# A change to a kernel

A Trainium2 kernel in raw Bass. Each change is traced through the code before it is run; then its result is given, and at the end why.

## The inputs

The reference program's inputs, by name, type and shape:

~~~text
x: float32 [8, 256, 512]
ctx_2048: float32 [8, 256, 512]
mask_Bx1x2048_fk1: float32 [8, 1, 512]
L0_attn_Wq: float32 [512, 512]
L0_attn_Wk: float32 [512, 512]
L0_attn_Wv: float32 [512, 512]
L0_attn_Wu: float32 [512, 512]
L0_attn_Wo: float32 [512, 512]
L0_xattn_Wq: float32 [256, 256]
L0_xattn_bq: float32 [256]
L0_xattn_Wk: float32 [256, 256]
L0_xattn_bk: float32 [256]
L0_xattn_Wv: float32 [256, 256]
L0_xattn_bv: float32 [256]
L0_ffn_router_weight: float32 [16, 512]
L0_ffn_router_bias: float32 [16]
L0_ffn_gate_up_proj: float32 [16, 512, 1024]
L0_ffn_gate_up_proj_bias: float32 [16, 1024]
L0_ffn_down_proj: float32 [16, 512, 512]
L0_ffn_down_proj_bias: float32 [16, 512]
~~~

## The kernel

This version passes the check below. Parts that the changes do not touch are left out, as marked.

~~~python
from contextlib import ExitStack
import concourse.bass as bass
from concourse import mybir
F32 = mybir.dt.float32
F32R = mybir.dt.float32r
BF16 = mybir.dt.bfloat16
I32 = mybir.dt.int32
U32 = mybir.dt.uint32
ALU = mybir.AluOpType
ACT = mybir.ActivationFunctionType
AX = mybir.AxisListType
P = 128
B, L, D = 8, 256, 512
TOK = B * L
NT = TOK // P
KC = D // P
LN_EPS = 1e-5
SPLITS = ((0, 0), (0, 1), (1, 0))
# ... lines 19 to 22 left out
def wait_apart(engine, registers, constant, *waits):
    values = []
    for (_, value), register in zip(waits, registers):
        if not isinstance(value, int):
            engine.reg_mov(register, value)
            value = register
        values.append(value)
    engine.wait_ge(*constant)
    for (semaphore, _), value in zip(waits, values):
        engine.wait_ge(semaphore, value)
def linear_attention(nc, A, x1):
    H, DH = 16, 32
    INV_SCALE = DH ** -0.5
    NG, TPG = 4, 4
    GT = TPG * P
    WQ, WK, WV, WU, WO = range(5)
    with ExitStack() as ctx:
        def sb(name, shape, dt=F32):
            return ctx.enter_context(nc.sbuf_tensor(name, shape, dt))
        def sem(name):
            return ctx.enter_context(nc.semaphore(name))
# ... lines 44 to 54 left out
        ident = sb("ident1", [P, P])
# ... lines 56 to 66 left out
        def bank(name):
            return ctx.enter_context(nc.psum_tensor(name, [P, D], F32))
        ps_q0, ps_k, ps_v, ps_u = bank("ps_q0"), bank("ps_k"), bank("ps_v"), bank("ps_u")
        ps_kv, ps_o, ps_t, ps_w = bank("ps_kv"), bank("ps_o"), bank("ps_t"), bank("ps_w")
        q_banks = [ps_k, ps_v, ps_u, ps_q0]
        w_loaded = [sem("w_loaded_even"), sem("w_loaded_odd")]
# ... lines 73 to 76 left out
        xT_hi = sem("xT_hi")
        xT_lo = sem("xT_lo")
# ... lines 79 to 81 left out
        k_kept, v_kept, u_kept = sem("k_kept"), sem("v_kept"), sem("u_kept")
# ... lines 83 to 86 left out
        y_made, y_added, y_stats, y_moments, y_rstd, x1_made = (
            sem("y_made"), sem("y_added"), sem("y_stats"), sem("y_moments"), sem("y_rstd"), sem("x1_made"))
# ... lines 89 to 107 left out
        def _(pool):
# ... lines 109 to 125 left out
            def gate(t, slot):
# ... lines 127 to 253 left out
        def _(dve):
            held = spare_registers(dve, "held1", 1)
# ... lines 256 to 331 left out
        def _(pe):
            def q_block(g, m, first):
# ... lines 334 to 340 left out
                for wi, xi in SPLITS:
                    for c in range(KC):
                        mm = nc.tensor.matmul(q_banks[m][:], w_split[:, WQ, wi, c, m * P:(m + 1) * P],
# ... lines 344 to 346 left out
            def project(g, i, w, first):
# ... lines 348 to 358 left out
                for wi, xi in SPLITS:
                    for c in range(KC):
                        mm = nc.tensor.matmul(out[:], xT_split[:, xi, c, i * P:(i + 1) * P],
# ... lines 362 to 364 left out
            def kv(b, slot):
# ... lines 366 to 369 left out
                for c in range(KC):
                    for i in range(2):
                        mm = nc.tensor.matmul(ps_kv[:, c * P:(c + 1) * P], k_sb[:, slot + i, c * P:(c + 1) * P],
                                              v_sb[:, slot + i, c * P:(c + 1) * P], start=(i == 0), stop=(i == 1))
                mm.then_inc(kv_made, 1)
            def attend(g, i, o_bank, first):
# ... lines 376 to 386 left out
                for c in range(KC):
                    mm = nc.tensor.matmul(o_bank[:, c * P:(c + 1) * P], qT[:, c, i * P:(i + 1) * P],
                                          kv_sb[:, c, :], start=True, stop=True)
                mm.then_inc(o_made, 1)
            def transpose_o(t):
# ... lines 392 to 394 left out
                for c in range(KC):
                    mm = nc.tensor.transpose(ps_t[:, c * P:(c + 1) * P], o_sb[:, c * P:(c + 1) * P], ident[:])
                mm.then_inc(t_made, 1)
            def project_out(t):
# ... lines 399 to 404 left out
                for wi, oi in SPLITS:
                    for c in range(KC):
                        mm = nc.tensor.matmul(ps_w[:], oT_split[:, oi, c, :], w_split[:, WO, wi, c, :],
# ... lines 408 to 453 left out
def cross_attention(nc, A, S, x):
    H, DH, C, T = 16, 16, 2 * P, D
    NQ, HQ, NC = 4, 4, T // P
    PENALTY = 4e6
    ROWS_A, ROWS_B = 6 * DH + 9, 6 * DH + 12
# ... lines 459 to 461 left out
    with ExitStack() as ctx:
        def sb(name, shape, dt=F32):
            return ctx.enter_context(nc.sbuf_tensor(name, shape, dt))
        def sem(name):
            return ctx.enter_context(nc.semaphore(name))
# ... lines 467 to 471 left out
        ident = sb("ident2", [P, P])
# ... lines 473 to 500 left out
        ps_a = [ctx.enter_context(nc.psum_tensor(f"ps_a{i}", [P, 2, T], F32)) for i in range(2)]
        ps_b = [ctx.enter_context(nc.psum_tensor(f"ps_b{i}", [P, T], F32)) for i in range(2)]
        ps_pv = ctx.enter_context(nc.psum_tensor("ps_pv", [P, T], F32))
        ps_misc = ctx.enter_context(nc.psum_tensor("ps_misc", [P, T], F32))
# ... lines 505 to 531 left out
        def _(sp):
            held = spare_registers(sp, "held2", 1)
            def wait(semaphore, value):
# ... lines 535 to 550 left out
            def load_stack(b, q, first):
# ... lines 552 to 554 left out
                for qk, stack in ((0, q_stack), (1, k_stack)):
# ... lines 556 to 558 left out
                    for n in (3, 2, 1):
                        dst = stack[at_row:at_row + n * DH, heads, :].rearrange("r h t -> r (h t)")
# ... lines 561 to 604 left out
            for r, i in enumerate((0, 1, 2, 3, 3, 3, 4, 4, 5)):
                if r == 0:
                    wait(rows_made, 6)
                sp.dma_start(S["rows_q"][:, r, :], row_parts[:, i, :]).then_inc(rows_stored, 16)
            for r, i in enumerate((6, 6, 6, 0, 1, 2, 0, 1, 0, 6, 6, 6)):
                sp.dma_start(S["rows_k"][:, r, :], row_parts[:, i, :]).then_inc(rows_stored, 16)
            wait(rows_stored, 16 * 21)
            for i in range(4):
                store_parts(0, i)
            wait(v_staged, 2)
# ... lines 615 to 646 left out
            def inputs_after(b):
                wait(v_staged, 2 * b + 4)
# ... lines 649 to 662 left out
            wait(x2_stored, 16 * B)
        @block.gpsimd
        def _(pool):
# ... lines 666 to 668 left out
            def split(b, i):
                k, s = 4 * b + i, i % 2
                pool.wait_ge(part1, k + 1)
                nc.gpsimd.tensor_tensor(rest[:, s], full[:, s], parts[:, s, 0], ALU.subtract).then_inc(rest1, 1)
                pool.wait_ge(part2, k + 1)
                nc.gpsimd.tensor_tensor(parts[:, s, 2], rest[:, s], parts[:, s, 1], ALU.subtract).then_inc(part3, 1)
            def finish_heads(b):
                pool.wait_ge(out_loaded, 80 * b + 80)
                nc.gpsimd.tensor_tensor(inv_sb[:], inv_sb[:], mask_out[:].unsqueeze(1).to_broadcast([P, 2, T]),
                                        ALU.mult).then_inc(attn_scaled, 1)
                pool.wait_ge(attn_scaled, b + 1)
                nc.gpsimd.tensor_tensor(num_sb[:], num_sb[:], inv_sb[:], ALU.mult).then_inc(attn_masked, 1)
# ... lines 681 to 703 left out
        def _(act):
# ... lines 705 to 712 left out
            def keep_o(b, q, first):
# ... lines 714 to 716 left out
                nc.scalar.activation(o_sb[:, q % 2], ps_pv[:], ACT.Copy).then_inc(o_kept, 1)
# ... lines 718 to 730 left out
        def _(dve):
            held = spare_registers(dve, "held2", 1)
            def row_split(src, j, k):
                nc.vector.tensor_copy(row_parts[:, j], src[:]).then_inc(mask_step, 1)
                dve.wait_ge(mask_step, k + 1)
                nc.vector.tensor_tensor(rest_rows[:], src[:], row_parts[:, j], ALU.subtract).then_inc(mask_step, 1)
# ... lines 737 to 739 left out
                nc.vector.tensor_tensor(row_parts[:, j + 2], rest_rows[:], row_parts[:, j + 1],
                                        ALU.subtract).then_inc(rows_made, 1)
            dve.wait_ge(consts_loaded, 96)
            nc.vector.memset(row_parts[:, 6], 1.0).then_inc(rows_made, 1)
            nc.vector.tensor_scalar(pen_rows[:], m_rows[:], -1.0, PENALTY, ALU.add, ALU.mult).then_inc(mask_step, 1)
# ... lines 745 to 756 left out
            def keep_max(m):
                dve.wait_ge(misc_made, m + 1)
                nc.vector.tensor_scalar(neg_max[:], ps_misc[0:HQ * NC, 0:P], -1.0, None, ALU.mult).then_inc(misc_kept, 1)
            def cut_max(k, m, first=False):
# ... lines 761 to 765 left out
                nc.vector.tensor_tensor(neg_rest[:], neg_max[:], neg_parts[:, 0], ALU.subtract).then_inc(max_step, 1)
# ... lines 767 to 769 left out
                nc.vector.tensor_tensor(neg_parts[:, 2], neg_rest[:], neg_parts[:, 1],
                                        ALU.subtract).then_inc(max_ready, 1)
            def keep_qk(b, i, m, first=False):
# ... lines 773 to 778 left out
                nc.vector.scalar_tensor_tensor(full[:, s], ps_misc[:], bias_qk[:, s, i // 2:i // 2 + 1], mask_in[:],
                                               ALU.add, ALU.mult).then_inc(misc_kept, 1)
# ... lines 781 to 787 left out
            def stage_v(b, i, m, first=False):
# ... lines 789 to 795 left out
                nc.vector.tensor_copy(mask_now[:, 2 * i:2 * i + 2],
                                      mask_col[:, bass.ds(b, 1), 2 * i:2 * i + 2].squeeze(1)).then_inc(v_staged, 1)
            def fill_v(b, first=False):
# ... lines 799 to 801 left out
                for c in range(NC):
                    nc.vector.tensor_scalar(v_aug[:, c, :, 0:DH], v_stage[:, c].rearrange("p (h d) -> p h d", h=H),
                                            mask_now[:, c:c + 1], None, ALU.mult).then_inc(v_filled, 1)
# ... lines 805 to 807 left out
            def moments(b):
                dve.wait_ge(attn_masked, b + 1)
                nc.vector.tensor_tensor(num_sb[:], num_sb[:], x[:, bass.ds(2 * b, 2), :], ALU.add).then_inc(y_added, 1)
# ... lines 811 to 813 left out
                wait_apart(dve, held, (consts_set, 2), (y_stats, 4 * b + 2))
# ... lines 815 to 817 left out
                nc.vector.tensor_scalar(mean_var[:, :, 1], mean_var[:, :, 1], LN_EPS, None, ALU.add).then_inc(
# ... lines 819 to 877 left out
        def _(pe):
            def scores_max(k, b, q, c, i, first=False):
# ... lines 880 to 883 left out
                for j in range(2):
                    h = HQ * q + 2 * i + j
                    mm = nc.tensor.matmul(ps_a[i][:, j], q_stack[0:ROWS_A, h, c * P:(c + 1) * P],
                                          k_stack[0:ROWS_A, h, :], start=True, stop=True)
                mm.then_inc(a_made[i], 1)
# ... lines 889 to 897 left out
            def values(b, q, c, first):
# ... lines 899 to 905 left out
                for g in range(HQ):
                    mm = nc.tensor.matmul(ps_pv[32 * g:32 * g + 32, :], v_aug[:, c, HQ * q + g, :],
                                          probs[:, c % 2, g], start=(c == 0), stop=(c == NC - 1))
                mm.then_inc(pv_made, 1)
# ... lines 910 to 912 left out
            def project_qk(b, i, m, first=False):
# ... lines 914 to 917 left out
                for c in range(2):
                    rhs = ctx_sb[:, c] if s else x[:, bass.ds(2 * b + c, 1), :].squeeze(1)
                    mm = nc.tensor.matmul(ps_misc[:], w2[:, s, c, o * P:(o + 1) * P], rhs,
                                          start=(c == 0), stop=(c == 1))
                mm.then_inc(misc_made, 1)
            def project_v(b, i, m):
                free_misc(m, False)
                for j in range(2):
                    sc = 2 * i + j
                    for c in range(2):
                        mm = nc.tensor.matmul(ps_misc[:, j * C:(j + 1) * C], ctx_sb[:, c, sc * P:(sc + 1) * P],
                                              w2[:, 2, c, :], start=(c == 0), stop=(c == 1))
                mm.then_inc(misc_made, 1)
            def transpose_max(m, par, k):
# ... lines 932 to 934 left out
                nc.tensor.transpose(ps_misc[0:HQ * NC, 0:P], row_max[:, par].rearrange("p h c -> p (h c)"),
                                    ident[:]).then_inc(misc_made, 1)
# ... lines 937 to 972 left out
                            if s in (1, 2, 5, 6):
                                i = (1, 2, 5, 6).index(s)
                                project_qk(b + 1, i, m + (1, 2, 4, 5)[i])
                            elif s in (9, 10):
                                project_v(b + 1, s - 9, m + s - 2)
            batch(0, True, False)
            with pe.Fori(1, B - 1) as b:
                batch(b, False, False)
# ... lines 981 to 990 stand in the diff
        def sem(name):
            return ctx.enter_context(nc.semaphore(name))
        rw = sb("rw", [P, KC, E_])
        rb = sb("rb", [P, E_])
        ident = sb("ident3", [P, P])
        before = sb("before", [P, P])
        ones = sb("ones3", [P, P])
        iota_p = sb("iota_p", [P, 1])
        iota_f = sb("iota_f", [P, P])
        xT = sb("xT3", [P, 2, KC, P])
# ... lines 1001 to 1012 stand in the diff
        n_tiles = sb("n_tiles", [P, E_])
# ... lines 1014 to 1025 stand in the diff
        payload = sb("payload", [P, 2, K_TOP, 2, TILES])
        empty = sb("empty", [P, TILES])
# ... lines 1028 to 1035 stand in the diff
        ps_s = ctx.enter_context(nc.psum_tensor("ps_s", [P, D], F32))
        loaded, set_ = sem("loaded3"), sem("set3")
        x_turned, x_kept, logit_made = sem("x_turned"), sem("x_kept"), sem("logit_made")
        step = sem("route_step")
        gap_made, exp_made = sem("gap_made"), sem("exp_made")
        sel_made, rank_made = sem("sel_made"), sem("rank_made")
        onehot_made, spread_done = sem("onehot_made"), sem("spread_done")
        dummy_stored, acc_stored = sem("dummy_stored"), sem("acc_stored")
        block = ctx.enter_context(nc.Block())
        @block.sync
        def _(sp):
            sp.dma_start(rw[:], A["router_w"]).then_inc(loaded, 16)
            sp.dma_start(rb[:], A["router_b"].to_broadcast([P, E_])).then_inc(loaded, 16)
            sp.dma_start(ident[:], A["ident"]).then_inc(loaded, 16)
# ... lines 1050 to 1059 stand in the diff
        def _(pool):
# ... lines 1061 to 1066 stand in the diff
                act.wait_ge(x_turned, t + 1)
                if t >= 2:
# ... lines 1069 to 1074 stand in the diff
        def _(dve):
            done = [0]
            def chain(instruction):
                done[0] += 1
                instruction.then_inc(step, 1)
                dve.wait_ge(step, done[0])
            dve.wait_ge(loaded, 96)
            dve.wait_ge(set_, 3)
            for t in range(NT):
                dve.wait_ge(logit_made, t + 1)
            chain(nc.vector.tensor_tensor(logits[:], ps_l[:, 0:NT * E_].rearrange("p (t e) -> p t e", t=NT),
                                          rb[:].unsqueeze(1).to_broadcast([P, NT, E_]), ALU.add))
            for t in range(NT):
                last = nc.vector.max(top[:, t], logits[:, t])
            chain(last)
            for t in range(NT):
                last = nc.vector.max_index(top_i[:, t], top[:, t], logits[:, t])
            nc.vector.tensor_tensor(gap[:], top[:, :, 0:K_TOP], top[:, :, 0:1].to_broadcast([P, NT, K_TOP]),
# ... lines 1093 to 1100 stand in the diff
            nc.vector.tensor_scalar(token1[:], iota_f[:, 0:NT], float(P), iota_p[:, 0:1], ALU.mult,
                                    ALU.add).then_inc(sel_made, 1)
            dve.wait_ge(exp_made, 1)
            chain(nc.vector.tensor_reduce(total[:], share[:], AX.X, ALU.add))
            chain(nc.vector.reciprocal(total[:], total[:]))
            chain(nc.vector.tensor_tensor(share[:], share[:], total[:].unsqueeze(2).to_broadcast([P, NT, K_TOP]),
                                          ALU.mult))
            dve.wait_ge(rank_made, 1)
            chain(nc.vector.tensor_copy(base[:], ps_r[:, NT * E_:(NT + 1) * E_]))
            chain(nc.vector.scalar_tensor_tensor(over[:], iota_f[:, 0:E_].unsqueeze(1).to_broadcast([P, E_, E_]),
# ... lines 1111 to 1131 left out
            for t in range(NT):
# ... lines 1133 to 1135 left out
                nc.vector.tensor_tensor(in_tile[:, s], iota_f[:].unsqueeze(1).to_broadcast([P, K_TOP, P]),
                                        lo_f[:, kk].unsqueeze(2).to_broadcast([P, K_TOP, P]), ALU.is_equal)
                chain(nc.vector.tensor_tensor(of_tile[:, s], iota_f[:, 0:TILES].unsqueeze(1).to_broadcast(
                    [P, K_TOP, TILES]), hi_f[:, kk].unsqueeze(2).to_broadcast([P, K_TOP, TILES]), ALU.is_equal))
                nc.vector.tensor_scalar(payload[:, s, :, 0], of_tile[:, s], token1[:, t:t + 1], None, ALU.mult)
                nc.vector.tensor_tensor(payload[:, s, :, 1], of_tile[:, s], share[:, t].unsqueeze(2).to_broadcast(
                    [P, K_TOP, TILES]), ALU.mult).then_inc(onehot_made, 1)
            chain(nc.vector.tensor_tensor(past[:], tile_end[0:1].unsqueeze(1).to_broadcast([1, TILES, E_]),
                                          iota_f[0:1, 0:TILES].unsqueeze(2).to_broadcast([1, TILES, E_]), ALU.is_le))
            chain(nc.vector.tensor_reduce(expert_f[:], past[:], AX.X, ALU.add))
# ... lines 1146 to 1151 stand in the diff
            chain(nc.vector.tensor_scalar(iota_p[:], iota_p[:], float(DUMMY + 1), None, ALU.add))
            chain(nc.vector.tensor_scalar(empty[:], empty[:], iota_p[:, 0:1], -1.0, ALU.mult, ALU.add))
            chain(nc.vector.tensor_tensor(tok_f[:], ps_s[:, 0:TILES], empty[:], ALU.add))
            chain(nc.vector.tensor_copy(G["token"][:], tok_f[:]))
            chain(nc.vector.tensor_copy(G["weight"][:], ps_s[:, TILES:2 * TILES]))
        @block.tensor
        def _(pe):
            pe.wait_ge(loaded, 96)
            def turn(t):
                if t >= 2:
                    pe.wait_ge(x_kept, t - 1)
                for c in range(KC):
                    mm = nc.tensor.transpose(ps_t[t % 2][:, c * P:(c + 1) * P], x[:, t, c * P:(c + 1) * P], ident[:])
                mm.then_inc(x_turned, 1)
            turn(0)
            for t in range(NT):
# ... lines 1168 to 1170 left out
                for c in range(KC):
                    mm = nc.tensor.matmul(ps_l[:, t * E_:(t + 1) * E_], xT[:, t % 2, c], rw[:, c, :],
                                          start=(c == 0), stop=(c == KC - 1))
                mm.then_inc(logit_made, 1)
            pe.wait_ge(sel_made, 1)
            nc.tensor.matmul(ps_r[:, 0:NT * E_], before[:], sel[:].rearrange("p t e -> p (t e)"),
                             start=True, stop=False, skip_group_check=True)
            nc.tensor.matmul(ps_r[:, 0:NT * E_], ones[:], sofar[:, 0:NT].rearrange("p t e -> p (t e)"),
                             start=False, stop=True, skip_group_check=True)
            nc.tensor.matmul(ps_r[:, NT * E_:(NT + 1) * E_], ones[:], sofar[:, NT], start=False, stop=True,
                             skip_group_check=True).then_inc(rank_made, 1)
            for t in range(NT):
                pe.wait_ge(onehot_made, t + 1)
                for k in range(K_TOP):
                    mm = nc.tensor.matmul(ps_s[:, 0:2 * TILES], in_tile[:, t % 2, k],
# ... lines 1186 to 1392 stand in the diff
            return ctx.enter_context(nc.sbuf_tensor(name, shape, dt))
        def sem(name):
            return ctx.enter_context(nc.semaphore(name))
        G4 = 4
        NG = NT // G4
        acc = sb("acc_sb", [P, NT, D])
        res = sb("res_sb", [P, NT, D])
        stats = sb("stats5", [P, NT, 6])
        mean_var = sb("mean_var5", [P, NT, 2])
        rstd = sb("rstd5", [P, NT])
        minus_half = sb("minus_half5", [P, NT])
        loaded = [sem(f"acc_loaded{i}") for i in range(NG)]
# ... lines 1405 to 1409 left out
        def _(sp):
            for g in range(NG):
                sp.dma_start(acc[:, G4 * g:G4 * g + G4], S["acc"][G4 * g * P:G4 * (g + 1) * P, :].rearrange(
                    "(t p) d -> p t d", p=P)).then_inc(loaded[g], 16)
# ... lines 1414 to 1428 left out
        def _(dve):
            def moments_of(g):
                dve.wait_ge(loaded[g], 16)
                for t in range(G4 * g, G4 * g + G4):
                    nc.vector.bn_stats(stats[:, t], acc[:, t]).then_inc(stats_made, 1)
# ... lines 1434 to 1438 left out
                nc.vector.tensor_scalar(mean_var[:, ts, 1], mean_var[:, ts, 1], LN_EPS, None, ALU.add).then_inc(
                    var_eps, 1)
            def apply(g):
                dve.wait_ge(rstd_made, g + 1)
                for t in range(G4 * g, G4 * g + G4):
                    nc.vector.tensor_scalar(res[:, t], acc[:, t], mean_var[:, t, 0:1], rstd[:, t:t + 1],
                                            ALU.subtract, ALU.mult).then_inc(normed, 1)
# ... lines 1446 to 1450 left out
SCRATCH = {
# ... lines 1452 to 1457 left out
    "x2": ([TOK + P, D], F32),
    "acc": ([TOK + P, D], F32),
}
def decoder_layer(nc, A, out):
    S = {name: nc.dram_tensor(f"scratch_{name}", shape, dt).ap() for name, (shape, dt) in SCRATCH.items()}
    with ExitStack() as ctx:
        def sb(name, shape, dt):
            return ctx.enter_context(nc.sbuf_tensor(name, shape, dt))
        G = {
# ... lines 1467 to 1472 stand in the diff
        with ExitStack() as keep:
# ... lines 1474 to 1481 stand in the diff
           L0_ffn_router_weight, L0_ffn_router_bias, L0_ffn_gate_up_proj, L0_ffn_gate_up_proj_bias,
           L0_ffn_down_proj, L0_ffn_down_proj_bias):
    import numpy as np
    import concourse.bacc as bacc
    from concourse.bass_utils import run_bass_kernel_spmd
    def rows_in(w):
        w = np.asarray(w)
        return w.reshape(-1, P, w.shape[-1]).transpose(1, 0, 2)
    tokens = np.asarray(x).reshape(TOK, D)
    mask = np.asarray(mask_Bx1x2048_fk1).reshape(B, D)
    gate_up, down = np.asarray(L0_ffn_gate_up_proj), np.asarray(L0_ffn_down_proj)
    gate_up_b = np.asarray(L0_ffn_gate_up_proj_bias)
    arrays = {
# ... lines 1495 to 1512 left out
        "iota_f": np.tile(np.arange(P, dtype=np.float32), (P, 1)),
# ... lines 1514 to 1523 left out
~~~

## The check

Each version is built for the chip and then run in the instruction-level simulator with its race detector on. The run must end, and the outputs must be finite and agree with the reference within bounds. A version can fail by a data race, a semaphore race, a deadlock, NaN or inf, wrong values, a read of memory that it has not written, or a refusal by the build. The simulator fills memory that was never written with NaN and refuses most reads of bytes that still belong to an earlier tile. The race detector takes semaphore waits and drains, with what follows from them, as order. Queue order serves between TensorE's matmuls and transposes, except in the row-tile case below; on another engine it does not order a compute instruction's write after an earlier compute instruction's read, whatever the distance. It also counts as data races, when nothing orders them, two engines on one PSUM bank and 32-partition quadrant, reads included; two matmuls from different row tiles of one tiling mode into one bank and quadrant; and two Pool instructions in which different Q7 cores both read or both write the same 16 partitions, the cores being counted from each operand's start partition. A wait on an engine's compute instruction covers its earlier compute instructions. Most reads of SBUF or PSUM bytes last written under another tensor's name are refused, padding included.

## Change 1, to the kernel above

~~~diff
--- before.py
+++ after.py
@@ -981,10 +981,10 @@
             batch(B - 1, False, True)
             values(B - 1, NQ - 1, NC - 1, False)
 E_, K_TOP = 16, 4
-TILES = TOK * K_TOP // P + E_
+TILES = (TOK * K_TOP + E_ * (P - 1)) // P
 DUMMY = TOK
-def route(nc, A, S, x, G):
-    W = NT * K_TOP
+def route(nc, A, S, x, G, W):
+    NP = NT * K_TOP
     with ExitStack() as ctx:
         def sb(name, shape, dt=F32):
             return ctx.enter_context(nc.sbuf_tensor(name, shape, dt))
@@ -1001,12 +1001,12 @@
         logits = sb("logits", [P, NT, E_])
         top = sb("top", [P, NT, 8])
         top_i = sb("top_i", [P, NT, 8], U32)
-        top_f = sb("top_f", [P, W])
+        top_f = sb("top_f", [P, NP])
         gap = sb("gap", [P, NT, K_TOP])
         share = sb("share", [P, NT, K_TOP])
         total = sb("total", [P, NT])
-        chosen = sb("chosen", [P, W, E_])
-        picked = sb("picked", [P, W, E_])
+        chosen = sb("chosen", [P, NP, E_])
+        picked = sb("picked", [P, NP, E_])
         sel = sb("sel", [P, NT, E_])
         sofar = sb("sofar", [P, NT + 1, E_])
         over = sb("over", [P, E_, E_])
@@ -1014,12 +1014,12 @@
         tile_end = sb("tile_end", [P, E_])
         base = sb("base", [P, E_])
         place = sb("place", [P, NT, E_])
-        slot = sb("slot", [P, W])
-        slot_i = sb("slot_i", [P, W], I32)
-        hi_i = sb("hi_i", [P, W], I32)
-        lo_i = sb("lo_i", [P, W], I32)
-        hi_f = sb("hi_f", [P, W])
-        lo_f = sb("lo_f", [P, W])
+        slot = sb("slot", [P, NP])
+        slot_i = sb("slot_i", [P, NP], I32)
+        hi_i = sb("hi_i", [P, NP], I32)
+        lo_i = sb("lo_i", [P, NP], I32)
+        hi_f = sb("hi_f", [P, NP])
+        lo_f = sb("lo_f", [P, NP])
         token1 = sb("token1", [P, NT])
         in_tile = sb("in_tile", [P, 2, K_TOP, P])
         of_tile = sb("of_tile", [P, 2, K_TOP, TILES])
@@ -1028,8 +1028,8 @@
         tok_f = sb("tok_f", [P, TILES])
         past = sb("past", [1, TILES, E_])
         expert_f = sb("expert_f", [1, TILES])
-        expert_i = sb("expert_i", [1, TILES], I32)
-        zero = sb("zero3", [P, D])
+        new_f = sb("new_f", [1, TILES])
+        zero = sb("zero3", [P, P])
         ps_t = [ctx.enter_context(nc.psum_tensor(f"ps_t{i}", [P, D], F32)) for i in range(2)]
         ps_l = ctx.enter_context(nc.psum_tensor("ps_l", [P, D], F32))
         ps_r = ctx.enter_context(nc.psum_tensor("ps_r", [P, D], F32))
@@ -1050,10 +1050,18 @@
             sp.dma_start(before[:], A["before"]).then_inc(loaded, 16)
             sp.dma_start(iota_p[:], A["iota_p"]).then_inc(loaded, 16)
             sp.dma_start(iota_f[:], A["iota_f"]).then_inc(loaded, 16)
+            load_weights(sp, A, W, 0)
+            load_biases(sp, A, W, 0, 0)
+            load_biases(sp, A, W, 1, 1)
+            sp.dma_start(W["ident"][:], A["ident"]).then_inc(W["small_loaded"][1], 16)
             sp.dma_start(S["acc"][0:TOK, :].rearrange("(t p) d -> p t d", p=P), x[:]).then_inc(acc_stored, 16)
             sp.wait_ge(set_, 3)
-            sp.dma_start(S["x2"][TOK:TOK + P, :], zero[:]).then_inc(dummy_stored, 16)
-            sp.dma_start(S["acc"][TOK:TOK + P, :], zero[:]).then_inc(dummy_stored, 16)
+            zeros = zero[:].unsqueeze(1).to_broadcast([P, KC, P])
+            sp.dma_start(S["x2"][TOK:TOK + P, :].rearrange("p (c d) -> p c d", c=KC), zeros).then_inc(dummy_stored, 16)
+            sp.dma_start(S["acc"][TOK:TOK + P, :].rearrange("p (c d) -> p c d", c=KC), zeros).then_inc(dummy_stored, 16)
+            sp.wait_ge(W["hi"], 3)
+            sp.wait_ge(W["lo"], 3)
+            load_weights(sp, A, W, 1)
             sp.wait_ge(dummy_stored, 32)
             sp.wait_ge(acc_stored, 16)
         @block.gpsimd
@@ -1061,6 +1069,8 @@
             nc.gpsimd.memset(ones[:], 1.0).then_inc(set_, 1)
             nc.gpsimd.memset(zero[:], 0.0).then_inc(set_, 1)
             nc.gpsimd.memset(sofar[:, 0], 0.0).then_inc(set_, 1)
+            for k in range(3):
+                split_lo(nc, pool, W, 0, 0, k)
         @block.scalar
         def _(act):
             for t in range(NT):
@@ -1069,6 +1079,8 @@
                     act.wait_ge(logit_made, t - 1)
                 nc.scalar.activation(xT[:, t % 2], ps_t[t % 2][:].rearrange("p (c t) -> p c t", c=KC),
                                      ACT.Copy).then_inc(x_kept, 1)
+            for k in range(3):
+                split_hi(nc, act, W, 0, 0, k)
             act.wait_ge(gap_made, 1)
             nc.scalar.activation(share[:], gap[:], ACT.Exp).then_inc(exp_made, 1)
         @block.vector
@@ -1093,8 +1105,8 @@
                                     ALU.subtract).then_inc(gap_made, 1)
             chain(last)
             chain(nc.vector.tensor_copy(top_f[:].rearrange("p (t k) -> p t k", t=NT), top_i[:, :, 0:K_TOP]))
-            chain(nc.vector.tensor_tensor(chosen[:], iota_f[:, 0:E_].unsqueeze(1).to_broadcast([P, W, E_]),
-                                          top_f[:].unsqueeze(2).to_broadcast([P, W, E_]), ALU.is_equal))
+            chain(nc.vector.tensor_tensor(chosen[:], iota_f[:, 0:E_].unsqueeze(1).to_broadcast([P, NP, E_]),
+                                          top_f[:].unsqueeze(2).to_broadcast([P, NP, E_]), ALU.is_equal))
             chain(nc.vector.tensor_reduce(sel[:], chosen[:].rearrange("p (t k) e -> p t e k", k=K_TOP), AX.X, ALU.add))
             for t in range(NT):
                 chain(nc.vector.tensor_tensor(sofar[:, t + 1], sofar[:, t], sel[:, t], ALU.add))
@@ -1146,6 +1158,10 @@
             chain(nc.vector.tensor_scalar(expert_f[:], expert_f[:], float(E_ - 1), None, ALU.min))
             chain(nc.vector.tensor_copy(G["expert"][:], expert_f[:]))
             chain(nc.vector.tensor_scalar(G["parity"][:], G["expert"][:], 1, None, ALU.bitwise_and))
+            chain(nc.vector.memset(new_f[:], 1.0))
+            chain(nc.vector.tensor_tensor(new_f[:, 1:], expert_f[:, 1:], expert_f[:, :-1], ALU.not_equal))
+            chain(nc.vector.scalar_tensor_tensor(new_f[:], expert_f[:], float(E_ - 1), new_f[:], ALU.is_lt, ALU.mult))
+            chain(nc.vector.tensor_copy(G["new"][:], new_f[:]))
             chain(nc.vector.tensor_scalar(G["last_tile"][:], tile_end[0:1], -1.0, None, ALU.add))
             dve.wait_ge(spread_done, NT)
             chain(nc.vector.tensor_scalar(empty[:], ps_s[:, 0:TILES], 0.0, None, ALU.is_equal))
@@ -1186,207 +1202,269 @@
                                           payload[:, t % 2, k].rearrange("p a t -> p (a t)"),
                                           start=(t == 0 and k == 0), stop=(t == NT - 1 and k == K_TOP - 1))
                 mm.then_inc(spread_done, 1)
-def experts(nc, A, S, G):
+def weight_buffers(nc, ctx):
+    def sb(name, shape, dt=F32):
+        return ctx.enter_context(nc.sbuf_tensor(name, shape, dt))
+    def sem(name):
+        return ctx.enter_context(nc.semaphore(name))
+    return {
+        "raw": sb("we_raw", [P, 3, KC, D]),
+        "split": sb("we_split", [P, 2, 3, 2, KC, D], F32R),
+        "bias": sb("we_bias", [P, 2, 3 * D]),
+        "ident": sb("ident4", [P, P]),
+        "loaded": sem("we_loaded"), "hi": sem("we_hi"), "lo": sem("we_lo"),
+        "small_loaded": [sem("be_loaded0"), sem("be_loaded1")],
+    }
+def load_weights(sp, A, W, e):
+    sp.dma_start(W["raw"][:], A["w_expert"][e] if isinstance(e, int) else
+                 A["w_expert"][bass.ds(e, 1)].squeeze(0)).then_inc(W["loaded"], 16)
+def load_biases(sp, A, W, e, s):
+    sp.dma_start(W["bias"][:, s], (A["b_expert"][e:e + 1] if isinstance(e, int) else
+                                   A["b_expert"][bass.ds(e, 1)]).to_broadcast([P, 3 * D])).then_inc(
+        W["small_loaded"][s], 16)
+def split_hi(nc, act, W, e, slot, k):
+    dst = W["split"][:, bass.ds(slot, 1), k, 0].squeeze(1)
+    act.wait_ge(W["loaded"], 16 * e + 16)
+    nc.scalar.activation(dst, W["raw"][:, k], ACT.Copy).then_inc(W["hi"], 1)
+def split_lo(nc, pool, W, e, slot, k, wait=None):
+    hi, lo = (W["split"][:, bass.ds(slot, 1), k, part].squeeze(1) for part in range(2))
+    (wait or pool.wait_ge)(W["hi"], 3 * e + k + 1)
+    nc.gpsimd.tensor_tensor(lo, W["raw"][:, k], hi, ALU.subtract).then_inc(W["lo"], 1)
+def experts(nc, A, S, G, W):
     U = 4
-    F = 3 * D
     LIMIT, ALPHA = 7.0, 1.702
+    GATE, UP, DOWN = range(3)
     with ExitStack() as ctx:
         def sb(name, shape, dt=F32):
             return ctx.enter_context(nc.sbuf_tensor(name, shape, dt))
         def sem(name):
             return ctx.enter_context(nc.semaphore(name))
-        ident = sb("ident4", [P, P])
+        ident, w, bias = W["ident"], W["split"], W["bias"]
         zero_row = sb("zero_row", [P, 1])
-        w = sb("w_expert", [P, 2, 3, KC, D])
-        bias = sb("bias_expert", [P, 2, F])
-        rows_at = [sb(f"rows_at{i}", [P, 1], U32) for i in range(U)]
+        from_rows = [sb(f"from_rows{i}", [P, 1], U32) for i in range(U)]
+        to_rows = sb("to_rows", [P, 1], U32)
         x_rows = [sb(f"x_rows{i}", [P, D]) for i in range(U)]
-        xT = sb("xT4", [P, 2, KC, P])
+        xT = sb("xT4", [P, 2, 2, KC, P], F32R)
         gate = sb("gate", [P, D])
         up = sb("up", [P, D])
         sig = sb("sig", [P, D])
         h = sb("h", [P, D])
-        hT = sb("hT", [P, KC, P])
+        hT = sb("hT", [P, 2, KC, P], F32R)
         y = [sb(f"y{i}", [P, D]) for i in range(U)]
         def bank(name):
             return ctx.enter_context(nc.psum_tensor(name, [P, D], F32))
         ps_g, ps_u, ps_x, ps_h, ps_y = bank("ps_g"), bank("ps_u2"), bank("ps_x"), bank("ps_h"), bank("ps_y")
-        w_loaded = [sem("we_loaded0"), sem("we_loaded1")]
-        at_set = sem("at_set")
+        from_set, to_set = sem("from_set"), sem("to_set")
         tables_read = sem("tables_read")
         gathered = [sem(f"gathered{i}") for i in range(U)]
-        x_turned, xT_kept = sem("xe_turned"), sem("xeT_kept")
-        gu_made, g_kept, u_kept = sem("gu_made"), sem("g_kept"), sem("ue_kept")
+        x_turned, xT_hi, xT_lo = sem("xe_turned"), sem("xeT_hi"), sem("xeT_lo")
+        g_made, u_made, g_kept, u_kept = sem("g_made"), sem("ue_made"), sem("g_kept"), sem("ue_kept")
         g_cut, u_cut, gated, sig_made, h_made = sem("g_cut"), sem("u_cut"), sem("gated"), sem("sig_made"), sem("h_made")
-        h_turned, hT_kept = sem("h_turned"), sem("hT_kept")
+        h_turned, hT_hi, hT_lo = sem("h_turned"), sem("hT_hi"), sem("hT_lo")
         y_made, y_biased, y_ready = sem("ye_made"), sem("y_biased"), sem("y_ready")
         added = sem("added")
         block = ctx.enter_context(nc.Block())
         def loop(engine, body):
             for j in range(U):
-                body(j, j, j == 0, False)
-            with engine.Fori(1, TILES // U - 1) as r:
+                body(j, j)
+            with engine.Fori(1, TILES // U) as r:
                 for j in range(U):
-                    body(U * r + j, j, False, False)
-            for j in range(U):
-                body(TILES - U + j, j, False, j == U - 1)
+                    body(U * r + j, j)
+            for i in range(TILES // U * U, TILES):
+                body(i, i % U)
+        def is_at(i, n):
+            return isinstance(i, int) and i == n
+        def below(i, n):
+            return isinstance(i, int) and i < n
         def pick(table, i):
             return table[:, i:i + 1] if isinstance(i, int) else table[:, bass.ds(i, 1)]
+        def four(psum):
+            return psum[:].rearrange("p (c t) -> p c t", c=KC)
         @block.sync
         def _(sp):
-            sp.dma_start(ident[:], A["ident"]).then_inc(w_loaded[1], 16)
-            sp.wait_ge(w_loaded[1], 16)
-            def load(e, s):
-                sp.dma_start(w[:, s], A["w_expert"][e] if isinstance(e, int) else
-                             A["w_expert"][bass.ds(e, 1)].squeeze(0)).then_inc(w_loaded[s], 16)
-                sp.dma_start(bias[:, s], (A["b_expert"][e:e + 1] if isinstance(e, int) else
-                                          A["b_expert"][bass.ds(e, 1)]).to_broadcast([P, F])).then_inc(w_loaded[s], 16)
-            load(0, 0)
-            load(1, 1)
+            def follow(e, s):
+                sp.wait_ge(W["hi"], 3 * e)
+                sp.wait_ge(W["lo"], 3 * e)
+                load_weights(sp, A, W, e)
+                last = sp.value_load(G["last_tile"][:, bass.ds(e - 2, 1)], min_val=0, max_val=TILES - 1)
+                sp.wait_ge(y_biased, last + 1)
+                load_biases(sp, A, W, e, s)
             with sp.Fori(1, E_ // 2) as r:
                 for s in range(2):
-                    e = 2 * r + s
-                    last = sp.value_load(G["last_tile"][:, bass.ds(e - 2, 1)], min_val=0, max_val=TILES - 1)
-                    sp.wait_ge(y_biased, last + 1)
-                    load(e, s)
+                    follow(2 * r + s, s)
         @block.gpsimd
         def _(pool):
             held = spare_registers(pool, "held4", 2)
-            def gather(i, j, first):
-                if not first:
+            def gather(i, j):
+                if not below(i, U):
                     pool.wait_ge(x_turned, i - U + 1)
-                    pool.wait_ge(added, 16 * (i - U + 1))
-                nc.gpsimd.tensor_copy(rows_at[j][:], pick(G["token"], i)).then_inc(at_set, 1)
-                wait_apart(pool, held, (tables_read, 1), (at_set, i + 1))
-                pool.indirect_dma_start(x_rows[j][:], None, S["x2"], bass.IndirectOffsetOnAxis(rows_at[j][:], 0))\
+                nc.gpsimd.tensor_copy(from_rows[j][:], pick(G["token"], i)).then_inc(from_set, 1)
+                wait_apart(pool, held, (tables_read, 1), (from_set, i + 1))
+                pool.indirect_dma_start(x_rows[j][:], None, S["x2"], bass.IndirectOffsetOnAxis(from_rows[j][:], 0))\
                     .then_inc(gathered[j], 16)
-            def scatter(i, j, first):
-                waits = [(y_ready, i + 1)] + ([] if first else [(added, 16 * i)])
-                wait_apart(pool, held, (tables_read, 1), *waits)
-                pool.indirect_dma_start(S["acc"], bass.IndirectOffsetOnAxis(rows_at[j][:], 0), y[j][:], None,
+            def scatter(i, j):
+                if not is_at(i, 0):
+                    pool.wait_ge(added, 16 * i)
+                nc.gpsimd.tensor_copy(to_rows[:], pick(G["token"], i)).then_inc(to_set, 1)
+                wait_apart(pool, held, (tables_read, 1), (to_set, i + 1), (y_ready, i + 1))
+                pool.indirect_dma_start(S["acc"], bass.IndirectOffsetOnAxis(to_rows[:], 0), y[j][:], None,
                                         compute_op=ALU.add).then_inc(added, 16)
             nc.gpsimd.memset(zero_row[:], 0.0).then_inc(tables_read, 1)
-            for j in range(2):
-                gather(j, j, True)
-            def body(i, j, first, last):
-                if not (isinstance(i, int) and i >= TILES - 2):
-                    gather(i + 2, (j + 2) % U, isinstance(i, int) and i + 2 < U)
-                if not first:
-                    scatter(i - 1, (j - 1) % U, isinstance(i, int) and i == 1)
+            for j in range(3):
+                gather(j, j)
+            def body(i, j):
+                if not (isinstance(i, int) and i >= TILES - 3):
+                    gather(i + 3, (j + 3) % U)
+                if not below(i, 2):
+                    scatter(i - 2, (j - 2) % U)
+                new = pool.value_load(pick(G["new"], i), min_val=0, max_val=1)
+                with pool.If(new == 1):
+                    e = pool.value_load(pick(G["expert"], i), min_val=0, max_val=E_ - 2)
+                    par = pool.value_load(pick(G["parity"], i), min_val=0, max_val=1)
+                    for k in range(3):
+                        split_lo(nc, pool, W, e + 1, 1 - par, k,
+                                 lambda semaphore, value: wait_apart(pool, held, (tables_read, 1), (semaphore, value)))
             loop(pool, body)
-            scatter(TILES - 1, U - 1, False)
+            scatter(TILES - 2, (TILES - 2) % U)
+            scatter(TILES - 1, (TILES - 1) % U)
             pool.wait_ge(added, 16 * TILES)
         @block.scalar
         def _(act):
-            def body(i, j, first, last):
-                def turn(ii, jj, free):
-                    act.wait_ge(x_turned, ii + 1)
-                    if not free:
-                        act.wait_ge(gu_made, ii - 1)
-                    nc.scalar.activation(xT[:, jj % 2], ps_x[:].rearrange("p (c t) -> p c t", c=KC),
-                                         ACT.Copy).then_inc(xT_kept, 1)
-                if first:
-                    turn(0, 0, True)
-                if not last:
-                    turn(i + 1, j + 1, isinstance(i, int) and i == 0)
-                if not first:
-                    act.wait_ge(h_turned, i)
-                    if not (isinstance(i, int) and i == 1):
-                        act.wait_ge(y_made, i - 1)
-                    nc.scalar.activation(hT[:], ps_h[:].rearrange("p (c t) -> p c t", c=KC), ACT.Copy)\
-                        .then_inc(hT_kept, 1)
+            def x_hi(i, j):
+                act.wait_ge(x_turned, i + 1)
+                if not below(i, 2):
+                    act.wait_ge(u_made, i - 1)
+                nc.scalar.activation(xT[:, j % 2, 0], four(ps_x), ACT.Copy).then_inc(xT_hi, 1)
+            def h_hi(i):
+                act.wait_ge(h_turned, i + 1)
+                if not is_at(i, 0):
+                    act.wait_ge(y_made, i)
+                nc.scalar.activation(hT[:, 0], four(ps_h), ACT.Copy).then_inc(hT_hi, 1)
+            def split_next(i, new, k):
+                with act.If(new == 1):
+                    e = act.value_load(pick(G["expert"], i), min_val=0, max_val=E_ - 2)
+                    par = act.value_load(pick(G["parity"], i), min_val=0, max_val=1)
+                    if not is_at(i, 0):
+                        act.wait_ge(y_made if k == DOWN else u_made, i)
+                    split_hi(nc, act, W, e + 1, 1 - par, k)
+            x_hi(0, 0)
+            def body(i, j):
+                if not is_at(i, 0):
+                    h_hi(i - 1)
                 act.wait_ge(g_cut, i + 1)
-                if not first:
+                if not is_at(i, 0):
                     act.wait_ge(h_made, i)
                 nc.scalar.activation(sig[:], gate[:], ACT.Sigmoid, scale=ALPHA).then_inc(sig_made, 1)
+                new = act.value_load(pick(G["new"], i), min_val=0, max_val=1)
+                split_next(i, new, GATE)
+                if not is_at(i, TILES - 1):
+                    x_hi(i + 1, j + 1)
+                split_next(i, new, UP)
+                split_next(i, new, DOWN)
             loop(act, body)
-            act.wait_ge(h_turned, TILES)
-            act.wait_ge(y_made, TILES - 1)
-            nc.scalar.activation(hT[:], ps_h[:].rearrange("p (c t) -> p c t", c=KC), ACT.Copy).then_inc(hT_kept, 1)
+            h_hi(TILES - 1)
         @block.vector
         def _(dve):
+            def x_lo(i, j):
+                dve.wait_ge(xT_hi, i + 1)
+                nc.vector.tensor_tensor(xT[:, j % 2, 1], four(ps_x), xT[:, j % 2, 0], ALU.subtract).then_inc(xT_lo, 1)
+            def h_lo(i):
+                dve.wait_ge(hT_hi, i + 1)
+                nc.vector.tensor_tensor(hT[:, 1], four(ps_h), hT[:, 0], ALU.subtract).then_inc(hT_lo, 1)
             def biases(i):
                 par = dve.value_load(pick(G["parity"], i), min_val=0, max_val=1)
                 return lambda k: bias[:, bass.ds(par, 1), k * D:(k + 1) * D].squeeze(1)
-            def finish(i, j, first):
+            def finish(i, j):
                 b = biases(i)
                 dve.wait_ge(y_made, i + 1)
-                if not (isinstance(i, int) and i < U - 1):
+                if not below(i, U - 1):
                     dve.wait_ge(added, 16 * (i - U + 2))
-                nc.vector.tensor_tensor(y[j][:], ps_y[:], b(2), ALU.add).then_inc(y_biased, 1)
+                nc.vector.tensor_tensor(y[j][:], ps_y[:], b(DOWN), ALU.add).then_inc(y_biased, 1)
                 dve.wait_ge(y_biased, i + 1)
                 nc.vector.tensor_scalar(y[j][:], y[j][:], pick(G["weight"], i), None, ALU.mult).then_inc(y_ready, 1)
-            def body(i, j, first, last):
+            x_lo(0, 0)
+            def body(i, j):
                 b = biases(i)
-                dve.wait_ge(gu_made, i + 1)
-                if not first:
+                dve.wait_ge(g_made, i + 1)
+                if not is_at(i, 0):
                     dve.wait_ge(h_made, i)
-                nc.vector.tensor_tensor(gate[:], ps_g[:], b(0), ALU.add).then_inc(g_kept, 1)
-                nc.vector.tensor_tensor(up[:], ps_u[:], b(1), ALU.add).then_inc(u_kept, 1)
+                nc.vector.tensor_tensor(gate[:], ps_g[:], b(GATE), ALU.add).then_inc(g_kept, 1)
                 dve.wait_ge(g_kept, i + 1)
                 nc.vector.tensor_scalar(gate[:], gate[:], LIMIT, None, ALU.min).then_inc(g_cut, 1)
+                if not is_at(i, 0):
+                    h_lo(i - 1)
+                dve.wait_ge(u_made, i + 1)
+                nc.vector.tensor_tensor(up[:], ps_u[:], b(UP), ALU.add).then_inc(u_kept, 1)
                 dve.wait_ge(u_kept, i + 1)
                 nc.vector.tensor_scalar(up[:], up[:], LIMIT, -LIMIT, ALU.min, ALU.max).then_inc(u_cut, 1)
+                if not is_at(i, TILES - 1):
+                    x_lo(i + 1, j + 1)
                 dve.wait_ge(u_cut, i + 1)
+                dve.wait_ge(g_cut, i + 1)
                 nc.vector.scalar_tensor_tensor(up[:], up[:], 1.0, gate[:], ALU.add, ALU.mult).then_inc(gated, 1)
                 dve.wait_ge(gated, i + 1)
                 dve.wait_ge(sig_made, i + 1)
-                if not first:
+                if not is_at(i, 0):
                     dve.wait_ge(h_turned, i)
                 nc.vector.tensor_tensor(h[:], up[:], sig[:], ALU.mult).then_inc(h_made, 1)
-                if not first:
-                    finish(i - 1, (j - 1) % U, False)
+                if not is_at(i, 0):
+                    finish(i - 1, (j - 1) % U)
             loop(dve, body)
-            finish(TILES - 1, U - 1, False)
+            h_lo(TILES - 1)
+            finish(TILES - 1, (TILES - 1) % U)
         @block.tensor
         def _(pe):
-            pe.wait_ge(w_loaded[1], 16)
-            def turn(i, j):
+            def transposes(out, rows):
+                for c in range(KC):
+                    mm = nc.tensor.transpose(out[:, c * P:(c + 1) * P], rows[:, c * P:(c + 1) * P], ident[:])
+                return mm
+            def turn_x(i, j):
                 pe.wait_ge(gathered[j], 16 // U * (i - j) + 16)
-                if not (isinstance(i, int) and i == 0):
-                    pe.wait_ge(xT_kept, i)
-                for c in range(KC):
-                    mm = nc.tensor.transpose(ps_x[:, c * P:(c + 1) * P], x_rows[j][:, c * P:(c + 1) * P], ident[:])
-                mm.then_inc(x_turned, 1)
-            def weights(i):
+                if not is_at(i, 0):
+                    pe.wait_ge(xT_lo, i)
+                transposes(ps_x, x_rows[j]).then_inc(x_turned, 1)
+            def turn_h(i):
+                pe.wait_ge(h_made, i + 1)
+                if not is_at(i, 0):
+                    pe.wait_ge(hT_lo, i)
+                transposes(ps_h, h).then_inc(h_turned, 1)
+            def products(out, left, par, k):
+                passes = [(c, a, b) for c in range(KC) for a, b in SPLITS]
+                for n, (c, a, b) in enumerate(passes):
+                    mm = nc.tensor.matmul(out[:], left[:, a, c], w[:, bass.ds(par, 1), k, b, c].squeeze(1),
+                                          start=(n == 0), stop=(n == len(passes) - 1))
+                return mm
+            def down(i):
+                par = pe.value_load(pick(G["parity"], i), min_val=0, max_val=1)
+                pe.wait_ge(hT_lo, i + 1)
+                if not is_at(i, 0):
+                    pe.wait_ge(y_biased, i)
+                products(ps_y, hT, par, DOWN).then_inc(y_made, 1)
+            pe.wait_ge(W["small_loaded"][0], 16)
+            pe.wait_ge(W["small_loaded"][1], 32)
+            turn_x(0, 0)
+            def body(i, j):
                 e = pe.value_load(pick(G["expert"], i), min_val=0, max_val=E_ - 1)
                 par = pe.value_load(pick(G["parity"], i), min_val=0, max_val=1)
-                return e, par
-            def down(i, first):
-                pe.wait_ge(h_made, i + 1)
-                if not first:
-                    pe.wait_ge(hT_kept, i)
-                for c in range(KC):
-                    mm = nc.tensor.transpose(ps_h[:, c * P:(c + 1) * P], h[:, c * P:(c + 1) * P], ident[:])
-                mm.then_inc(h_turned, 1)
-                par = pe.value_load(pick(G["parity"], i), min_val=0, max_val=1)
-                pe.wait_ge(hT_kept, i + 1)
-                if not first:
-                    pe.wait_ge(y_biased, i)
-                for c in range(KC):
-                    mm = nc.tensor.matmul(ps_y[:], hT[:, c], w[:, bass.ds(par, 1), 2, c].squeeze(1),
-                                          start=(c == 0), stop=(c == KC - 1))
-                mm.then_inc(y_made, 1)
-            turn(0, 0)
-            def body(i, j, first, last):
-                e, par = weights(i)
-                pe.wait_ge(w_loaded[0], e // 2 * 32 + 32)
-                pe.wait_ge(w_loaded[1], (e + 1) // 2 * 32 + 16)
-                pe.wait_ge(xT_kept, i + 1)
-                if not first:
+                pe.wait_ge(W["hi"], 3 * e + 3)
+                pe.wait_ge(W["lo"], 3 * e + 3)
+                pe.wait_ge(W["small_loaded"][0], e // 2 * 16 + 16)
+                pe.wait_ge(W["small_loaded"][1], (e + 1) // 2 * 16 + 16)
+                pe.wait_ge(xT_lo, i + 1)
+                if not is_at(i, 0):
                     pe.wait_ge(g_kept, i)
+                products(ps_g, xT[:, j % 2], par, GATE).then_inc(g_made, 1)
+                if not is_at(i, 0):
+                    turn_h(i - 1)
                     pe.wait_ge(u_kept, i)
-                for k, out in ((0, ps_g), (1, ps_u)):
-                    for c in range(KC):
-                        mm = nc.tensor.matmul(out[:], xT[:, j % 2, c], w[:, bass.ds(par, 1), k, c].squeeze(1),
-                                              start=(c == 0), stop=(c == KC - 1))
-                mm.then_inc(gu_made, 1)
-                if not last:
-                    turn(i + 1, (j + 1) % U)
-                if not first:
-                    down(i - 1, isinstance(i, int) and i == 1)
+                products(ps_u, xT[:, j % 2], par, UP).then_inc(u_made, 1)
+                if not is_at(i, TILES - 1):
+                    turn_x(i + 1, (j + 1) % U)
+                if not is_at(i, 0):
+                    down(i - 1)
             loop(pe, body)
-            down(TILES - 1, False)
+            turn_h(TILES - 1)
+            down(TILES - 1)
 def last_norm(nc, S, out):
     with ExitStack() as ctx:
         def sb(name, shape, dt=F32):
@@ -1467,6 +1545,7 @@
             "token": sb("slot_token", [P, TILES], U32),
             "weight": sb("slot_weight", [P, TILES], F32),
             "expert": sb("tile_expert", [1, TILES], I32),
+            "new": sb("tile_new", [1, TILES], I32),
             "parity": sb("tile_parity", [1, TILES], I32),
             "last_tile": sb("expert_last", [1, E_], I32),
         }
@@ -1474,8 +1553,9 @@
             x = keep.enter_context(nc.sbuf_tensor("x_keep", [P, NT, D], F32))
             linear_attention(nc, A, x)
             cross_attention(nc, A, S, x)
-            route(nc, A, S, x, G)
-        experts(nc, A, S, G)
+            W = weight_buffers(nc, keep)
+            route(nc, A, S, x, G, W)
+            experts(nc, A, S, G, W)
         last_norm(nc, S, out)
 def kernel(x, ctx_2048, mask_Bx1x2048_fk1, L0_attn_Wq, L0_attn_Wk, L0_attn_Wv, L0_attn_Wu, L0_attn_Wo,
            L0_xattn_Wq, L0_xattn_bq, L0_xattn_Wk, L0_xattn_bk, L0_xattn_Wv, L0_xattn_bv,
~~~

### Trace

1. Inventory, in diff order.
 - `TILES` becomes (8192 + 2032)//128 = 79 (was 80); `route` and `experts` take `W`.
 - `W` becomes `NP` = 64 for the local buffers; `expert_i` goes, `new_f` comes, `zero` shrinks to [P, P].
 - Route's sync queue loads expert 0, biases 0 and 1 and the identity, stores zeros through a broadcast, then loads expert 1.
 - Route's Pool and ScalarE split expert 0.
 - VectorE makes `G["new"]`.
 - New helpers: `weight_buffers` with `raw`, `split`, `bias`, `ident` and five semaphores, plus `load_*` and `split_*`.
 - `experts` is rewritten: hi/lo F32R operands, runtime `If` for splits, three gathers ahead, scatter two behind, an odd tail.
 - `decoder_layer` keeps `x_keep` and `W` alive through `experts`.

2. Tile count. The most that rounding up per expert can give is floor((8192 + 16·127)/128) = 79. The loop covers 0..3, r = 1..18 gives 4..75, and `range(76, 79)` gives 76, 77, 78 with slots 0, 1, 2. Every tile runs once. `ps_s[:, 0:2 * TILES]` is 158 columns, inside one bank.

3. SBUF in route, in bytes.
 - `x_keep`: 32768. `raw` 24576, `split` 98304, `bias` 12288, `ident` 512: 135680. Together 168448.
 - `G`: five of 316 plus 64 = 1644, making 170092.
 - Route: `rw` 256, `rb` 64, three [P, P] constants 1536, `iota_p` 4, `iota_f` 512, `xT` 4096, `logits` 1024, `top` and `top_i` 1024, `top_f`, `gap`, `share` 768, `total` 64: 9348.
 - `chosen`, `picked` 8192, `sel` 1024, `sofar` 1088, `over` 1024, `n_tiles`, `tile_end`, `base` 192, `place` 1024, six slot tables 1536, `token1` 64: running 23492.
 - `in_tile` 4096, `of_tile` 2528, `payload` 5056, `empty`, `tok_f` 632, `past` 5056, `expert_f`, `new_f` 632, `zero` 512: 42004.
 - Total 212096. The Trainium skill's SBUF page gives about 208 KiB usable, about 212,800. That leaves some 700; rounding each tensor to 32 bytes costs 64. The old [P, D] `zero` would have added 1536 and overflowed. It fits narrowly. `experts` needs 170092 + 36888 = 206980. PSUM is five banks in each.

4. `G["new"]`. `memset(new_f, 1.0)`, then entries 1.. are `not_equal` to the left neighbour, then multiplied by `expert < 15`. Each goes through `chain`, so the same-engine reads are waited. Tile 0 gives 1; the first tile of expert 15 gives 0; tiles past the end are clamped to 15 and give 0. `value_load` with maximum `E_ - 2` sits inside the `If`, so it sees at most 14. Could an expert without a tile be skipped? Then the split that its first tile starts, the next expert's, would be missed and PE would stall on `hi`. How `n_tiles` is formed is left out; with 8192 choices over 16 experts an empty one is unlikely, but the printed lines do not exclude it.

5. Route traffic. `loaded` still counts 6 · 16 = 96. ScalarE waits `W["loaded"]` 16, writes hi; Pool waits `hi` k+1, writes lo. The sync queue waits `hi` 3 and `lo` 3 before expert 1 overwrites `raw`. Both readers are thus finished. ScalarE's splits precede `gap_made`, but depend on only the DMA, and all its `x_kept` work is done, so no cycle. `zeros` repeats a source, which the skill's DMA page permits; the destination names each element once. The expert-1 load may outlive the block, yet its reader waits `loaded` 32.

6. Bias semaphores. `small_loaded[1]` gets biases 1 and the identity; PE waits 32 first, so neither can stand for the other. e=1: (2)//2·16+16 = 32. e=3: 48. e=15: 144 = 8·16+16. Slot 0, e=14: 128 = 8·16. VectorE reads biases after `g_made`, which follows those PE waits. The reload of slot e%2 waits `y_biased` of the last tile of e−2, the last bias reader.

7. Weight slots. On tile i, first of expert e, ScalarE writes slot 1−par, last used by tile i−1. GATE and UP wait `u_made` i, DOWN waits `y_made` i; both cover tile i−1. Pool's lo write follows `hi` at 3(e+1)+k+1, so it inherits those orders. PE waits `hi` and `lo` at 3e+3. `raw` for e waits `hi`, `lo` at 3e. At e=2, counts are 6 only after expert 1's split at tile 0. All 15 new tiles give 48 increments in total with route's three, matching e=15.

8. Cycle in tile i? PE: gate(i), `turn_h(i-1)`, up(i), `turn_x(i+1)`, `down(i-1)`. ScalarE: `h_hi(i-1)` needs `h_turned` i, which follows gate(i); sigmoid needs `g_cut` i+1, made before VectorE's `h_lo(i-1)`. Split GATE needs `u_made` i, from body i−1. `x_hi(i+1)` needs `turn_x(i+1)`, whose wait on `xT_lo` i+1 is already met. Split DOWN needs `down(i-1)`, which needs `hT_lo` i, supplied by `h_hi(i-1)` at ScalarE's start. Load e at the first tile of e−1 depends on `y_biased` of the last tile of e−3, which VectorE finishes in an earlier body. No cycle is found.

9. PSUM sharing between ScalarE and VectorE. The PSUM page counts two readers on one bank as a collision. `x_lo` waits `xT_hi` i+1 and `h_lo` waits `hT_hi` i+1, so reads follow each other; PE rewrites after `xT_lo` or `hT_lo`. `ps_g` waits `g_kept`, `ps_u` waits `u_kept`, `ps_y` waits `y_biased`. Each bank has an ordered writer.

10. Reuse in SBUF. xT slot of tile i+1: `x_hi` waits `u_made` i, covering tile i−1. hT: `h_hi(i)` waits `y_made` i. `gate`, `up`: body start waits `h_made` i, after `sig_made`. `sig` waits `h_made`; `h` waits `h_turned`. The multiply waits both `u_cut` and `g_cut`. All close.

11. Pool. Gather(4) waits `x_turned` 1, so `from_rows[0]` and `x_rows[0]` are free; PE waits `gathered[0]` 4·4+16 = 32. Body 75 gathers 78, body 76 none. Scatter(t) waits `added` 16t before rewriting `to_rows`, so one accumulate is in flight at a time. Body 78 scatters 76, then 77 (slot 1) and 78 (slot 2). VectorE's y of tile 4 waits `added` 32, beyond the needed 16. `finish(t)` in body t+1 needs scatter t−3, issued in Pool body t−1, whose wait is `y_ready` of that tile. No loop.

12. Operands. `left[:, a, c]` is [P, P], the weight slice [P, D], both F32R; `SPLITS` pairs hi·hi, hi·lo, lo·hi over four c, started at n = 0 and stopped at n = 11. Transposes stay F32 with an F32 identity. Pool touches only SBUF; each VectorE subtraction has one PSUM input. Dropping lo·lo loses little.

13. Weighing. No certain fault is found. Remaining risks are the margin of some 700 bytes, the runtime `If` with `1 - par` as a slot, and an empty expert. The riskiest new access is the hi write into the slot PE has just used, closed by `act.wait_ge(y_made if k == DOWN else u_made, i)`. The forecast is a pass.

Verdict before the run: it passes the check (chance of passing: 77 in 100).

### Result

The version passed the check.

## Why change 1 passed

A near version failed with a data race:

~~~text
RaceCondition: Single-core race (core 0)
WRITE(y0) without proper synchronization with prior op WRITE(y0) which is DVE instruction #1013, but this WRITE is only synchronized with DVE instructions through #1012.
Prior Instruction I-9050 : DVE TensorScalarPtr wait:S[y_biased]>=1 out=[dt.float32@y0_set:[[512, 128], [1, 512]]] in=[dt.float32@y0_set:[[512, 128], [1, 512]], dt.float32@slot_weight_set:[[79, 128], [1, 1]]] op0=AluOpType.mult reverse0=False op1=AluOpType.bypass reverse1=False apply_transpose=False is_tensor_scalar_addr=False is_scalar_tensor_tensor=False is_tensor_tensor_scan=False negate_second_output=False  update:S[y_ready]++1
[cut]
~~~

From that version to this one:

~~~diff
--- before.py
+++ after.py
@@ -1385,6 +1385,4 @@
             x_lo(0, 0)
             def body(i, j):
-                if not (below(i, 2)):
-                    finish(i - 2, (j - 2) % U)
                 b = biases(i)
                 dve.wait_ge(g_made, i + 1)
~~~

`finish` is the fragile place. It writes `y[j]` twice, and its last write, the multiply that raises `y_ready`, has no wait behind it inside `finish`. The next writer of the slot must learn of it some other way.

Here `finish` runs once per tile, as `finish(i - 1, (j - 1) % U)` at the end of `body`, so `y[0]` is next written for tile 4. That call first executes `dve.wait_ge(added, 16 * (i - U + 2))`, which is 32. Scatter 0 counts into `added`, and its `wait_apart` required `y_ready` 1, so the wait covers tile 0's multiply and the scatter's read of `y[0]`.

The near version keeps that call and adds `finish(i - 2, (j - 2) % U)` at the start of `body`. Body 1 ends with `finish(0, 0)` and body 2 opens with it again. The `added` wait is skipped by `below(i, U - 1)`, and `y_made` 1 was already met. The only known VectorE order is then the multiply's own wait `S[y_biased]>=1`, which reaches #1012, while the multiply is #1013, as the message says. The second write is cut from the message; it is likely the repeated bias add.

The deciding rule comes from the message: queue order alone does not order two VectorE writes.

On a chip. No chip run of this version is shown, and a pass in the simulator leaves that open.

The trace in hindsight. The forecast was right. Step 11 covers the reuse of the slot: tile 4's y waits for `added` 32, and scatter 0 behind it waits for `y_ready`. It did not spell out the write after the multiply, but gave the counts that order it.

Step 8 has one slip: `hT_lo` is raised by VectorE's `h_lo(i-1)`, which follows `h_hi(i-1)`, not by `h_hi` itself; the absence of a cycle still holds, since `h_lo(i-1)` comes after `g_cut` of tile i and needs only `hT_hi` i. The SBUF sum recounts to 212096 bytes in route, with 64 more for rounding, and to 206980 in `experts`.

The pass settles that both fit the build and that the runtime `If` with `1 - par` is accepted. Step 4 rested on the left-out forming of `n_tiles` and a guess that no expert is empty; the pass settles only that no split was missed for the tested inputs.

To carry over. When a software-pipelined stage is moved to another place in a loop body, list every call that remains and check that the stage runs once for each tile. Then follow the next round's wait back to the stage's last write, not its first.
